# Small side loads of the first adjacency pieces on the scalar engine's DMA queue, into a new SBUF tile with its own semaphore

A Trainium2 kernel in raw Bass, reviewed for correctness before it was run.

## The reference

~~~python
import numpy as np
import jax
import jax.numpy as jnp
def _softmax(x, axis=-1):
    return jax.nn.softmax(x, axis=axis)
def _gelu(x):
    return jax.nn.gelu(x, approximate=True)
def _silu(x):
    return jax.nn.silu(x)
def _sigmoid(x):
    return jax.nn.sigmoid(x)
def _layernorm(x, axis=-1, eps=1e-05):
    m = jnp.mean(x, axis=axis, keepdims=True)
    v = jnp.var(x, axis=axis, keepdims=True)
    return (x - m) / jnp.sqrt(v + eps)
def _scatter_add(tgt, idx, src, axis=0):
    return tgt.at[idx].add(src)
def _segment_sum(src, seg, n):
    return jax.ops.segment_sum(src, seg, n)
kernel_name = 'mk_adj_preln_d1_adj_r2_30725a'
def setup_inputs(seed: int=0):
    np.random.seed(seed)
    _w = jnp.asarray
    def _rec_inputs():
        import jax
        import jax.numpy as jnp
        _gk = jax.random.key(seed)
        x = -0.0005207 + 1.001 * jax.random.normal(jax.random.fold_in(_gk, 1), (8192, 128), jnp.float32)
        _a = jax.random.bernoulli(jax.random.fold_in(_gk, 2), 0.00195312, (8192, 8192))
        _a = jnp.logical_or(_a, jnp.swapaxes(_a, -1, -2))
        _a = jnp.logical_or(_a, jnp.eye(8192, dtype=bool))
        _af = _a.astype(jnp.float32)
        _af = _af * jax.random.uniform(jax.random.fold_in(_gk, 3), (8192, 8192), jnp.float32, 0.05, 1)
        adj = _af
        return (x, adj)
    x, adj = _rec_inputs()
    def _L0_gnn_setup():
        import jax, jax.numpy as jnp
        import numpy as np
        ALPHA = 0.1
        N, F = (8192, 128)
        key = jax.random.key(seed)
        k1, k2, k3 = jax.random.split(key, 3)
        x = jax.random.normal(k1, (N, F), dtype=jnp.float32)
        adj = jax.random.uniform(k2, (N, N), dtype=jnp.float32)
        h = jax.random.normal(k3, (N, F), dtype=jnp.float32)
        return {'x': x, 'adj': adj, 'h': h}
    _L0_gnn_all = _L0_gnn_setup()
    _L0_gnn_in = {k: v for k, v in _L0_gnn_all.items() if k in ('h',)}
    del _L0_gnn_all
    return {'x': x, 'adj': adj, 'L0_gnn_h': _L0_gnn_in['h']}
def reference(x, adj, L0_gnn_h):
    import jax
    import jax.numpy as jnp
    def _L0_gnn_ref(x, adj, h):
        import jax, jax.numpy as jnp
        import numpy as np
        ALPHA = 0.1
        N, F = (8192, 128)
        return (1.0 - ALPHA) * (adj @ x) + ALPHA * h
    h = jnp.maximum(_layernorm(x, axis=-1), 0.0)
    x = x + _L0_gnn_ref(h, adj, L0_gnn_h)
    return x
_drawn_inputs = setup_inputs
def setup_inputs(seed=0):
    import zlib
    import numpy as np
    out = dict(_drawn_inputs(seed))
    spreads = {}
    factors = {'L0_gnn_h': 3.787}
    for name, (base, spread) in spreads.items():
        noise = np.random.default_rng([zlib.crc32(name.encode()), seed]).standard_normal(out[name].shape)
        drawn = base * np.exp(spread * noise) if base else spread * noise
        out[name] = jnp.asarray(drawn.astype(out[name].dtype))
    for name, factor in factors.items():
        out[name] = (out[name] * factor).astype(out[name].dtype)
    return out
~~~

## The kernel before

This version passed the check below.

~~~python
from contextlib import ExitStack
import concourse.bass as bass
from concourse import mybir
N, F = 8192, 128
P = 128
BLOCKS = N // P
SEG = 512
CHUNKS = N // SEG
QUAD = 4
PIECE = QUAD * SEG
ALPHA = 0.1
EPS = 1e-5
WIDE = 8
QUADS = WIDE // QUAD
WIDE_PIECES = BLOCKS * QUADS
TALL_PIECES = BLOCKS // QUAD
PIECES = WIDE_PIECES + (CHUNKS - WIDE) * TALL_PIECES
NATIVE = QUADS
RAW_SLOTS, SPLIT_SLOTS = 6, 3
EARLY, EARLY_LOW = 24, 6
PARTS = {_q: 2 for _q in range(EARLY)}
LOW_PARTS = {_q: 2 for _q in range(EARLY_LOW)}
PART = PIECE // 2
UNIT = 4
UNITS = BLOCKS // UNIT
X_RING, H_RING = 6, 4
GROUPS = [(0, 1), (1, UNIT)] + [(_b, _b + UNIT) for _b in range(UNIT, BLOCKS, UNIT)]
LOAD_X_AT = {4: 1}
STATS_AT, AGGREGATE_AT, SHIFT_AT = {3: list(range(UNIT, 2 * UNIT))}, {3: 2}, {4: 2}
SCALE_AT, HIGH_H_AT, LOW_H_AT = {5: (1, 0), 6: (1, 1)}, {6: 1}, {7: 1}
for _u in range(2, UNITS):
    _d = UNIT * QUADS * _u - 11
    LOAD_X_AT[_d] = _u
    for _k in range(UNIT):
        STATS_AT[_d + _k] = [_u * UNIT + _k]
    AGGREGATE_AT[_d + 4] = SHIFT_AT[_d + 5] = _u + 1
    SCALE_AT[_d + 7], SCALE_AT[_d + 8] = (_u, 0), (_u, 1)
    HIGH_H_AT[_d + 9] = LOW_H_AT[_d + 10] = _u
FINISH = [(0, WIDE_PIECES), (1, WIDE_PIECES + 3)]
for _j in range(1, CHUNKS - WIDE):
    FINISH.append((WIDE + _j - 1, WIDE_PIECES + TALL_PIECES * _j + 1))
    if _j + 1 < WIDE:
        FINISH.append((_j + 1, WIDE_PIECES + TALL_PIECES * _j + 8))
FINISH.append((CHUNKS - 1, PIECES))
FINISH_AT = {at: n for n, (_, at) in enumerate(FINISH)}
TURN_OF = {c: n for n, (c, _) in enumerate(FINISH)}
RES_RING = 8
RES_LOAD_AT, RES_SUM_AT = {}, {}
for _n, (_, _at) in enumerate(FINISH):
    RES_LOAD_AT[44 + 10 * _n if _n < RES_RING else _at - 9] = _n
    RES_SUM_AT[45 + 10 * _n if _n < RES_RING else _at - 8] = _n
WARM_UP = 15
def parts(q):
    n = PARTS.get(q, 1)
    width = PIECE // n
    return [(i, slice(i * width, (i + 1) * width)) for i in range(n)]
def split_through(q, i=None):
    own = PARTS.get(q, 1) if i is None else i + 1
    return sum(PARTS.get(k, 1) for k in range(NATIVE, q)) + own
def low_parts(q):
    n = LOW_PARTS.get(q, 1)
    width = PIECE // n
    return [(i, slice(i * width, (i + 1) * width)) for i in range(n)]
def low_through(q, i=None):
    own = LOW_PARTS.get(q, 1) if i is None else i + 1
    return sum(LOW_PARTS.get(k, 1) for k in range(NATIVE, q)) + own
def part_of(q, seg):
    return seg * PARTS.get(q, 1) // QUAD
def low_part_of(q, seg):
    return seg * LOW_PARTS.get(q, 1) // QUAD
def pieces_of_chunk(c):
    if c < WIDE:
        return WIDE_PIECES - QUADS + c // QUAD + 1
    return WIDE_PIECES + (c - WIDE + 1) * TALL_PIECES
def build(nc, x, adj_early, adj_wide, adj_tall, res, out):
    fp32, fp32r, bf16 = mybir.dt.float32, mybir.dt.float32r, mybir.dt.bfloat16
    ALU = mybir.AluOpType
    ACT = mybir.ActivationFunctionType
    ctx = ExitStack()
    with ctx:
        def sb(name, shape, dt=fp32):
            return ctx.enter_context(nc.sbuf_tensor(name, shape, dt))
        def sem(name):
            return ctx.enter_context(nc.semaphore(name))
        h_hi = sb("h_hi", [P, BLOCKS, F], fp32r)
        h_lo = sb("h_lo", [P, BLOCKS, F], fp32r)
        raw = sb("raw", [P, RAW_SLOTS, PIECE])
        a_hi = sb("a_hi", [P, SPLIT_SLOTS, PIECE], fp32r)
        a_lo = sb("a_lo", [P, SPLIT_SLOTS, PIECE], fp32r)
        x_sb = sb("x_sb", [P, X_RING * UNIT, F])
        h_full = sb("h_full", [P, H_RING * UNIT, F])
        res_sb = sb("res_sb", [P, 2, SEG])
        residual = sb("residual", [P, RES_RING, SEG])
        finished = sb("finished", [P, 2, SEG])
        stats = sb("stats", [P, BLOCKS, 6])
        mean_var = sb("mean_var", [P, BLOCKS, 2])
        var_eps = sb("var_eps", [P, BLOCKS])
        exponent = sb("exponent", [P, UNIT])
        rstd = sb("rstd", [P, BLOCKS])
        shift = sb("shift", [P, BLOCKS])
        warm = sb("warm", [P, SEG // 2], bf16)
        acc = ctx.enter_context(nc.psum_tensor("acc", [P, WIDE, SEG], fp32))
        x_landed = [sem(f"x_landed{n}") for n in range(UNITS + 1)]
        part_landed = [[sem(f"part_landed{s}_{i}") for i in range(2)] for s in range(RAW_SLOTS)]
        raw_landed = [sem(f"raw_landed{s}") for s in range(RAW_SLOTS)]
        res_landed = sem("res_landed")
        stored = [sem(f"stored{s}") for s in range(2)]
        warm_ready = sem("warm_ready")
        exponent_ready = sem("exponent_ready")
        stats_ready = sem("stats_ready")
        mean_var_ready = sem("mean_var_ready")
        var_eps_ready = sem("var_eps_ready")
        rstd_ready = sem("rstd_ready")
        positive_ready = sem("positive_ready")
        scale_ready = sem("scale_ready")
        first_h_ready = sem("first_h_ready")
        h_full_ready = sem("h_full_ready")
        h_hi_ready = sem("h_hi_ready")
        h_lo_ready = sem("h_lo_ready")
        hi_ready = sem("hi_ready")
        lo_ready = sem("lo_ready")
        piece_used = sem("piece_used")
        residual_ready = sem("residual_ready")
        finished_ready = sem("finished_ready")
        def landed_turn(q):
            return sum(1 for k in range(q % RAW_SLOTS, q + 1, RAW_SLOTS) if (k in PARTS) == (q in PARTS))
        def wait_landed(engine, q, i):
            if q in PARTS:
                engine.wait_ge(part_landed[q % RAW_SLOTS][i], 16 * landed_turn(q))
            else:
                engine.wait_ge(raw_landed[q % RAW_SLOTS], 16 * landed_turn(q))
        def in_x(k):
            return k % (X_RING * UNIT)
        def in_h(k):
            return k % (H_RING * UNIT)
        block = ctx.enter_context(nc.Block())
        @block.sync
        def _(sp):
            def load_x(n, a, b):
                if a >= X_RING * UNIT:
                    sp.wait_ge(h_full_ready, a // UNIT - X_RING + 1)
                sp.dma_start(x_sb[:, in_x(a):in_x(a) + b - a, :], x[:, a:b, :]).then_inc(x_landed[n], 16)
            def load_piece(q):
                if q >= RAW_SLOTS + NATIVE:
                    sp.wait_ge(lo_ready, low_through(q - RAW_SLOTS))
                elif q >= RAW_SLOTS:
                    sp.wait_ge(piece_used, q - RAW_SLOTS + 1)
                for i, cols in parts(q):
                    if q in PARTS:
                        source = adj_early[q, i, :, :]
                    elif q < WIDE_PIECES:
                        source = adj_wide[q - EARLY, :, :]
                    else:
                        source = adj_tall[q - WIDE_PIECES, :, :]
                    landed = part_landed[q % RAW_SLOTS][i] if q in PARTS else raw_landed[q % RAW_SLOTS]
                    sp.dma_start(raw[:, q % RAW_SLOTS, cols], source).then_inc(landed, 16)
            def load_residual(n):
                if n:
                    sp.wait_ge(residual_ready, n)
                sp.dma_start(res_sb[:, :, :], res[FINISH[n][0], :, :, :]).then_inc(res_landed, 16)
            def store(n):
                sp.wait_ge(finished_ready, n + 1)
                sp.dma_start(out[FINISH[n][0], :, :], finished[:, n % 2, :]).then_inc(stored[n % 2], 16)
            load_x(0, 0, 1)
            load_piece(0)
            load_x(1, 1, UNIT)
            for q in range(1, PIECES):
                if q in LOAD_X_AT:
                    u = LOAD_X_AT[q]
                    load_x(u + 1, u * UNIT, (u + 1) * UNIT)
                load_piece(q)
                if q in RES_LOAD_AT:
                    load_residual(RES_LOAD_AT[q])
                if q - RAW_SLOTS - 1 in FINISH_AT:
                    store(FINISH_AT[q - RAW_SLOTS - 1])
            last = len(FINISH) - 1
            sp.wait_ge(finished_ready, last + 1)
            sp.dma_start(out[FINISH[last][0], :, 0:SEG // 2],
                         finished[:, last % 2, 0:SEG // 2]).then_inc(stored[last % 2], 16)
            sp.wait_ge(finished_ready, last + 2)
            sp.dma_start(out[FINISH[last][0], :, SEG // 2:SEG],
                         finished[:, last % 2, SEG // 2:SEG]).then_inc(stored[last % 2], 16)
            sp.wait_ge(stored[(last + 1) % 2], 16 * ((last + 1) // 2))
            sp.wait_ge(stored[last % 2], 16 * (last // 2 + 2))
        @block.gpsimd
        def _(pool):
            nc.gpsimd.memset(warm[:, :], 0.0).then_inc(warm_ready, 1)
            nc.gpsimd.memset(exponent[:, :], -0.5).then_inc(exponent_ready, 1)
            pool.wait_ge(exponent_ready, 1)
            for g, (a, b) in enumerate(GROUPS):
                pool.wait_ge(var_eps_ready, g + 1)
                nc.gpsimd.tensor_tensor(rstd[:, a:b], var_eps[:, a:b], exponent[:, 0:b - a],
                                        ALU.pow).then_inc(rstd_ready, 1)
        @block.scalar
        def _(act):
            def scale_h(blocks):
                for k in blocks:
                    last = nc.scalar.activation(h_full[:, in_h(k), :], x_sb[:, in_x(k), :], ACT.Relu,
                                                bias=shift[:, k:k + 1], scale=rstd[:, k:k + 1])
                return last
            def high_h(u):
                act.wait_ge(h_full_ready, u + 1)
                a, at = u * UNIT, in_h(u * UNIT)
                nc.scalar.activation(h_hi[:, a:a + UNIT, :], h_full[:, at:at + UNIT, :],
                                     ACT.Copy).then_inc(h_hi_ready, 1)
            def scale_unit(u, half):
                a = u * UNIT + 2 * half
                if half == 0:
                    g = next(g for g, (first, end) in enumerate(GROUPS) if first <= a < end)
                    act.wait_ge(scale_ready, g)
                    if u >= H_RING:
                        act.wait_ge(h_lo_ready, u - H_RING + 1)
                last = scale_h(range(a, a + 2))
                if half == 1:
                    last.then_inc(h_full_ready, 1)
            act.wait_ge(scale_ready, 1)
            scale_h(range(1, UNIT)).then_inc(h_full_ready, 1)
            act.wait_ge(first_h_ready, 1)
            high_h(0)
            for q in range(NATIVE, PIECES):
                for i, cols in parts(q):
                    wait_landed(act, q, i)
                    if i == 0 and q >= NATIVE + SPLIT_SLOTS:
                        act.wait_ge(piece_used, q - SPLIT_SLOTS + 1)
                    nc.scalar.activation(a_hi[:, q % SPLIT_SLOTS, cols], raw[:, q % RAW_SLOTS, cols],
                                         ACT.Copy).then_inc(hi_ready, 1)
                if q in SCALE_AT:
                    scale_unit(*SCALE_AT[q])
                if q in HIGH_H_AT:
                    high_h(HIGH_H_AT[q])
        @block.vector
        def _(dve):
            def statistics(k):
                return nc.vector.bn_stats(stats[:, k, :], x_sb[:, in_x(k), :])
            def wait_x(k):
                if k % UNIT == 0 and k:
                    dve.wait_ge(x_landed[k // UNIT + 1], 16)
            def aggregate(g):
                a, b = GROUPS[g]
                dve.wait_ge(stats_ready, g + 1)
                for k in range(a, b):
                    last = nc.vector.bn_aggr(mean_var[:, k, :], stats[:, k, :])
                last.then_inc(mean_var_ready, 1)
                dve.wait_ge(mean_var_ready, g + 1)
                nc.vector.tensor_scalar(var_eps[:, a:b], mean_var[:, a:b, 1], EPS, None,
                                        ALU.add).then_inc(var_eps_ready, 1)
            def make_shift(g):
                a, b = GROUPS[g]
                dve.wait_ge(rstd_ready, g + 1)
                nc.vector.scalar_tensor_tensor(out=shift[:, a:b], in0=mean_var[:, a:b, 0], scalar=-1.0,
                                               in1=rstd[:, a:b], op0=ALU.mult,
                                               op1=ALU.mult).then_inc(scale_ready, 1)
            def low_h(u):
                a, at = u * UNIT, in_h(u * UNIT)
                dve.wait_ge(h_hi_ready, u + 1)
                nc.vector.tensor_tensor(h_lo[:, a:a + UNIT, :], h_full[:, at:at + UNIT, :],
                                        h_hi[:, a:a + UNIT, :].bitcast(fp32), ALU.subtract).then_inc(h_lo_ready, 1)
            def low_a(q):
                for i, cols in low_parts(q):
                    dve.wait_ge(hi_ready, split_through(q, i if q in LOW_PARTS else None))
                    if i == 0 and q >= NATIVE + SPLIT_SLOTS:
                        dve.wait_ge(piece_used, q - SPLIT_SLOTS + 1)
                    nc.vector.tensor_tensor(a_lo[:, q % SPLIT_SLOTS, cols], raw[:, q % RAW_SLOTS, cols],
                                            a_hi[:, q % SPLIT_SLOTS, cols].bitcast(fp32),
                                            ALU.subtract).then_inc(lo_ready, 1)
            def add_residual(n):
                dve.wait_ge(res_landed, 16 * (n + 1))
                if n >= RES_RING:
                    dve.wait_ge(finished_ready, n - RES_RING + 1)
                nc.vector.scalar_tensor_tensor(out=residual[:, n % RES_RING, :], in0=res_sb[:, 1, :], scalar=ALPHA,
                                               in1=res_sb[:, 0, :], op0=ALU.mult,
                                               op1=ALU.add).then_inc(residual_ready, 1)
            def finish(n, cols):
                c = FINISH[n][0]
                if cols.start == 0:
                    dve.wait_ge(residual_ready, n + 1)
                    dve.wait_ge(piece_used, pieces_of_chunk(c))
                    if n >= 2:
                        dve.wait_ge(stored[n % 2], 16 * (n // 2))
                nc.vector.scalar_tensor_tensor(out=finished[:, n % 2, cols], in0=acc[:, c % WIDE, cols],
                                               scalar=1.0 - ALPHA, in1=residual[:, n % RES_RING, cols],
                                               op0=ALU.mult, op1=ALU.add).then_inc(finished_ready, 1)
            dve.wait_ge(x_landed[0], 16)
            statistics(0).then_inc(stats_ready, 1)
            aggregate(0)
            nc.vector.tensor_scalar(x_sb[:, 0, :], x_sb[:, 0, :], mean_var[:, 0, 0:1], 0.0, ALU.subtract,
                                    ALU.max).then_inc(positive_ready, 1)
            dve.wait_ge(positive_ready, 1)
            dve.wait_ge(rstd_ready, 1)
            nc.vector.tensor_scalar(h_full[:, 0, :], x_sb[:, 0, :], rstd[:, 0:1], None,
                                    ALU.mult).then_inc(first_h_ready, 1)
            dve.wait_ge(x_landed[1], 16)
            for k in range(1, UNIT):
                last = statistics(k)
            last.then_inc(stats_ready, 1)
            aggregate(1)
            make_shift(1)
            low_h(0)
            for q in range(NATIVE, PIECES):
                low_a(q)
                for k in STATS_AT.get(q, []):
                    wait_x(k)
                    last = statistics(k)
                    if any(k == end - 1 for _, end in GROUPS):
                        last.then_inc(stats_ready, 1)
                if q in AGGREGATE_AT:
                    aggregate(AGGREGATE_AT[q])
                if q in SHIFT_AT:
                    make_shift(SHIFT_AT[q])
                if q in LOW_H_AT:
                    low_h(LOW_H_AT[q])
                if q in FINISH_AT:
                    finish(FINISH_AT[q], slice(0, SEG))
                if q in RES_SUM_AT:
                    add_residual(RES_SUM_AT[q])
            last = len(FINISH) - 1
            finish(last, slice(0, SEG // 2))
            finish(last, slice(SEG // 2, SEG))
        @block.tensor
        def _(pe):
            pe.wait_ge(warm_ready, 1)
            for _ in range(WARM_UP):
                nc.tensor.matmul(acc[:, WIDE - 1, 0:SEG // 2], warm[:, 0:P], warm[:, :], start=True, stop=True)
            pe.wait_ge(first_h_ready, 1)
            for q in range(NATIVE):
                for j in range(QUAD):
                    wait_landed(pe, q, part_of(q, j))
                    last = nc.tensor.matmul(acc[:, q * QUAD + j, :], h_full[:, 0, :],
                                            raw[:, q, j * SEG:(j + 1) * SEG], start=True, stop=False)
                last.then_inc(piece_used, 1)
            for q in range(NATIVE, WIDE_PIECES):
                k, quad, slot = q // QUADS, q % QUADS, q % SPLIT_SLOTS
                fresh = quad == 0 and (k == 1 or k % UNIT == 0)
                if fresh:
                    pe.wait_ge(h_hi_ready, k // UNIT + 1)
                for j in range(QUAD):
                    cols = slice(j * SEG, (j + 1) * SEG)
                    pe.wait_ge(hi_ready, split_through(q, part_of(q, j)))
                    nc.tensor.matmul(acc[:, quad * QUAD + j, :], h_hi[:, k, :], a_hi[:, slot, cols],
                                     start=False, stop=False)
                if fresh:
                    pe.wait_ge(h_lo_ready, k // UNIT + 1)
                for j in range(QUAD):
                    cols = slice(j * SEG, (j + 1) * SEG)
                    nc.tensor.matmul(acc[:, quad * QUAD + j, :], h_lo[:, k, :], a_hi[:, slot, cols],
                                     start=False, stop=False)
                for j in range(QUAD):
                    cols = slice(j * SEG, (j + 1) * SEG)
                    pe.wait_ge(lo_ready, low_through(q, low_part_of(q, j)))
                    last = nc.tensor.matmul(acc[:, quad * QUAD + j, :], h_hi[:, k, :], a_lo[:, slot, cols],
                                            start=False, stop=(k == BLOCKS - 1))
                last.then_inc(piece_used, 1)
            for q in range(WIDE_PIECES, PIECES):
                c, p = WIDE + (q - WIDE_PIECES) // TALL_PIECES, (q - WIDE_PIECES) % TALL_PIECES
                slot, bank = q % SPLIT_SLOTS, acc[:, c % WIDE, :]
                if p == 0:
                    pe.wait_ge(finished_ready, TURN_OF[c % WIDE] + 1)
                pe.wait_ge(hi_ready, split_through(q))
                for b in range(QUAD):
                    k, cols = p * QUAD + b, slice(b * SEG, (b + 1) * SEG)
                    nc.tensor.matmul(bank, h_hi[:, k, :], a_hi[:, slot, cols], start=(k == 0), stop=False)
                    nc.tensor.matmul(bank, h_lo[:, k, :], a_hi[:, slot, cols], start=False, stop=False)
                pe.wait_ge(lo_ready, low_through(q))
                for b in range(QUAD):
                    k, cols = p * QUAD + b, slice(b * SEG, (b + 1) * SEG)
                    last = nc.tensor.matmul(bank, h_hi[:, k, :], a_lo[:, slot, cols], start=False,
                                            stop=(k == BLOCKS - 1))
                last.then_inc(piece_used, 1)
def kernel(x, adj, L0_gnn_h):
    import numpy as np
    import concourse.bacc as bacc
    from concourse.bass_utils import run_bass_kernel_spmd
    x, adj, h0 = np.asarray(x), np.asarray(adj), np.asarray(L0_gnn_h)
    wide = WIDE * SEG
    adj_wide = np.ascontiguousarray(
        adj[:wide].reshape(QUADS, QUAD, SEG, BLOCKS, P).transpose(3, 0, 4, 1, 2)
    ).reshape(WIDE_PIECES, P, PIECE)
    adj_early = np.ascontiguousarray(adj_wide[:EARLY].reshape(EARLY, P, 2, PART).transpose(0, 2, 1, 3))
    adj_tall = np.ascontiguousarray(
        adj[wide:].reshape(CHUNKS - WIDE, SEG, TALL_PIECES, QUAD, P).transpose(0, 2, 4, 3, 1)
    ).reshape(PIECES - WIDE_PIECES, P, PIECE)
    x_t = x.reshape(CHUNKS, SEG, F).transpose(0, 2, 1)
    h0_t = h0.reshape(CHUNKS, SEG, F).transpose(0, 2, 1)
    arrays = {
        "x_dram": np.ascontiguousarray(x.reshape(BLOCKS, P, F).transpose(1, 0, 2)),
        "early_dram": adj_early,
        "wide_dram": np.ascontiguousarray(adj_wide[EARLY:]),
        "tall_dram": adj_tall,
        "res_dram": np.ascontiguousarray(np.stack([x_t, h0_t], axis=2)),
    }
    nc = bacc.Bacc("TRN2", target_bir_lowering=False, num_devices=1)
    ins = [nc.dram_tensor(name, a.shape, mybir.dt.from_np(a.dtype), kind="ExternalInput").ap()
           for name, a in arrays.items()]
    out = nc.dram_tensor("out_dram", (CHUNKS, F, SEG), mybir.dt.float32, kind="ExternalOutput").ap()
    build(nc, *ins, out)
    result = run_bass_kernel_spmd(nc, [arrays], core_ids=[0]).results[0]["out_dram"]
    return np.ascontiguousarray(result.reshape(CHUNKS, F, SEG).transpose(0, 2, 1)).reshape(N, F)
~~~

## The change

The change adds a small SBUF tile, `heads`, and has the Activation queue fetch the first eight columns of both halves of adjacency pieces 0, 1 and 2 at the start of the scalar program. The loads go out while the scalar engine would otherwise be waiting for the first shift values. They run beside the bulk loads on the sync queue and report to a semaphore of their own. The arithmetic and the existing hand-offs between engines stay as they were.

~~~diff
--- before.py
+++ after.py
@@ -98,15 +98,17 @@
         exponent = sb("exponent", [P, UNIT])
         rstd = sb("rstd", [P, BLOCKS])
         shift = sb("shift", [P, BLOCKS])
         warm = sb("warm", [P, SEG // 2], bf16)
+        heads = sb("heads", [P, 6, 8])
         acc = ctx.enter_context(nc.psum_tensor("acc", [P, WIDE, SEG], fp32))
         x_landed = [sem(f"x_landed{n}") for n in range(UNITS + 1)]
         part_landed = [[sem(f"part_landed{s}_{i}") for i in range(2)] for s in range(RAW_SLOTS)]
         raw_landed = [sem(f"raw_landed{s}") for s in range(RAW_SLOTS)]
         res_landed = sem("res_landed")
         stored = [sem(f"stored{s}") for s in range(2)]
         warm_ready = sem("warm_ready")
+        heads_landed = sem("heads_landed")
         exponent_ready = sem("exponent_ready")
         stats_ready = sem("stats_ready")
         mean_var_ready = sem("mean_var_ready")
         var_eps_ready = sem("var_eps_ready")
@@ -212,8 +214,11 @@
                         act.wait_ge(h_lo_ready, u - H_RING + 1)
                 last = scale_h(range(a, a + 2))
                 if half == 1:
                     last.then_inc(h_full_ready, 1)
+            for q in range(3):
+                act.dma_start(heads[:, 2 * q:2 * q + 2, :], adj_early[q, :, :, 0:8].rearrange("i p n -> p i n")
+                              ).then_inc(heads_landed, 16)
             act.wait_ge(scale_ready, 1)
             scale_h(range(1, UNIT)).then_inc(h_full_ready, 1)
             act.wait_ge(first_h_ready, 1)
             high_h(0)
~~~

## The check

The check is the build for the chip, then a run in the instruction-level simulator with its race detector on. The run must end, and the outputs must be finite and agree with the reference within bounds. The ways it can end:

A. it passes
B. a data race: two accesses to the same memory (SBUF, PSUM or DRAM) that nothing orders, a PSUM bank conflict among them
C. a semaphore race: a wait that different increments can meet, or an increment or clear that is not ordered with a wait and can change what the wait sees
D. deadlock or hang: instructions wait on each other for ever, whether the build finds the cycle, the simulator stops, or the run times out
E. NaN or inf turns up in an output or on the way
F. wrong values: finite, but they differ from the reference by more than the check allows
G. a read of memory that was never written or still holds another tile's data, or an access out of bounds
H. the build refuses the kernel: no space, an operand or instruction that the hardware rules do not allow, or a check of the builder such as low-precision accumulation
I. the chip stops the program with an error

## The review, before the run

**What changed.** One SBUF tensor `heads` [128, 6, 8] fp32, one semaphore `heads_landed`, and three `act.dma_start` calls placed before `act.wait_ge(scale_ready, 1)`. No instruction reads `heads` and nothing waits on `heads_landed`. The risks are therefore space, operand legality, overlap, and what an unawaited DMA does at the end.

**SBUF space (tightest number).** Bytes per partition:
- `h_hi` and `h_lo`: 65536.
- `raw`: 49152.
- `a_hi` and `a_lo`: 49152.
- `x_sb` 12288, `h_full` 8192, `res_sb` 4096, `residual` 16384, `finished` 4096.
- `stats` 1536, `mean_var` 512, `var_eps` 256, `exponent` 16, `rstd` 256, `shift` 256, `warm` 512.

That makes 212240 before the change. `heads` adds 6·8·4 = 192, giving 212432, or 212448 if `exponent` is rounded up to 32 bytes. The Trainium skill's SBUF page gives about 208 KiB usable on trn2, which is 212992. About 540 bytes remain. A few built-in constants of 32 bytes each would still fit, but this margin is thin.

**Semaphores.** 17 `x_landed`, 12 `part_landed`, 6 `raw_landed`, `res_landed`, 2 `stored`, 17 single ones and the new one make 56, far below 256.

**Shapes and bounds.** `adj_early` is (24, 2, 128, 1024). `adj_early[q, :, :, 0:8]` is [2, 128, 8], and `rearrange("i p n -> p i n")` makes it [128, 2, 8]. The destination `heads[:, 2 * q:2 * q + 2, :]` is also [128, 2, 8], and q = 2 ends at row 6 of 6. Both sides are fp32, so there is no cast, which matters because a casting DMA must come from GpSimd. The partition comes from dim 0 on the SBUF side. The permutation is on the DRAM side, and the last dimension is contiguous, in runs of 32 bytes. That is slow per byte but legal. Each DMA has 256 runs over 16 engines, far from any descriptor limit.

**Issuing engine.** ACT is a hardware-DGE issuer like SP, so a plain copy from it is allowed.

**Data races.** The three destinations are rows 0–1, 2–3 and 4–5, which are disjoint. `heads` is its own allocation, live until the `ExitStack` closes, so it shares no bytes with another tile. The source in DRAM is also read by `load_piece(0..2)`, and both sides only read. No PSUM bank is touched.

**Semaphore race.** Three DMAs in flight add 16 each to `heads_landed`. Sharing a semaphore is dangerous when a wait can be met by a mixture of increments, and here there is no wait. No existing semaphore receives a new increment, so `split_through`, `low_through`, `landed_turn` and the `piece_used` counts are unchanged.

**Deadlock.** The new DMAs carry no wait. ACT issues them and goes on to `scale_ready`, whose producers (DVE `make_shift(1)`, GpSimd `rstd`) do not depend on ACT's later work. SP's loads do not depend on `heads`.

**End of program.** SP's last waits cover all stores: 16·8 on `stored[0]` and 16·9 on `stored[1]`. `heads_landed` reaches 48 with no consumer. The DMAs are issued at the very start, before hundreds of adjacency pieces, so they land long before the end. The remaining doubt is whether a closing semaphore clear or a detector objects to an increment that no wait orders. The code contains no such clear.

**Uninitialised reads and numerics.** `heads` is written and never read. Every matmul, activation and vector operand is as before, so the outputs should match the previous version's.

**Least trusted place.** The unawaited `.then_inc(heads_landed, 16)`, followed by the SBUF margin. Neither gives a concrete failure.

Chances: A 84%, B 3%, C 4%, D 1%, E 0.5%, F 0.5%, G 1%, H 5%, I 1%.

Forecast: A

## The result

The version failed with a semaphore race.

~~~text
SemaphoreRace: The program ends on core 0 but no engine of the core is ordered after these semaphore increments. Wait for each on core 0 before the program ends (a plain Pool drain also waits for Pool's own DMAs):
  semaphore $139 heads_landed: Activation (I-717) (incremented it to 16), Activation (I-718) (incremented it to 32), Activation (I-719) (incremented it to 48)
~~~

## The repair

A later version passed the same check. Against the failing version:

~~~diff
--- before.py
+++ after.py
@@ -218,6 +218,7 @@
             for q in range(3):
                 act.dma_start(heads[:, 2 * q:2 * q + 2, :], adj_early[q, :, :, 0:8].rearrange("i p n -> p i n")
                               ).then_inc(heads_landed, 16)
+            act.wait_ge(heads_landed, 48)
             act.wait_ge(scale_ready, 1)
             scale_h(range(1, UNIT)).then_inc(h_full_ready, 1)
             act.wait_ge(first_h_ready, 1)
~~~

## Why

**The fault.** The change starts three loads from the Activation queue and counts them on a new semaphore: `for q in range(3):` with `act.dma_start(heads[:, 2 * q:2 * q + 2, :], ...)` and `.then_inc(heads_landed, 16)`. No line on any engine waits on `heads_landed`. A DMA runs on after its issuing engine has moved on, so ACT's next line, `act.wait_ge(scale_ready, 1)`, says nothing about whether the loads have landed.

**How the message comes about.** Three trips of 16 give 16, 32 and 48. These are the three values that the tool prints for I-717, I-718 and I-719. At the end of the program the checker looks for some engine of the core that is ordered after each increment. For `heads_landed` it finds none, and it reports all three.

Nothing else supplies the order indirectly. SP's last lines are `sp.wait_ge(stored[(last + 1) % 2], 16 * ((last + 1) // 2))` and `sp.wait_ge(stored[last % 2], 16 * (last // 2 + 2))`. With `last` = 15 they wait for 128 and 144. Those are the stores' own semaphores, and they say nothing about loads that ACT issued. The Trainium skill's page "DMA: Bandwidth & Descriptors" says that completion is not first-in first-out even per issuing engine, and that the completion semaphore is the ordering a kernel has. That the loads are issued early makes them likely to land early, but likely is not ordered. The allowance that the message makes for a plain Pool drain covers Pool's own DMAs, and these belong to Activation.

The rest of the kernel keeps the rule. `x_landed` and `res_landed` are waited on by DVE, `part_landed` by ACT and the tensor engine, `raw_landed` by ACT, and `stored` by DVE and at the end by SP. The message accordingly names `heads_landed` alone.

**The repair.** One line is added after the loop: `act.wait_ge(heads_landed, 48)`. The value 48 is the whole sum, so the wait can pass only when all three loads have delivered their full counts. A wait for 16 or 32 would not name particular loads, since all three share one semaphore. ACT is then ordered after every increment before its program goes on to its end.

This cures the fault that was reported, and does more than quiet the check: the loads are now known to be complete before the program ends. It does not give them a use, because `heads` is still read by nothing. The loop, the tile shape, the `rearrange` and the SBUF space are the same in the failing and the passing version, so none of them is at fault.

**Not settled.** The place of the wait, ahead of `act.wait_ge(scale_ready, 1)`, is one choice. The same wait at the end of the ACT program would also put ACT after the increments and would stall it less at the start (not run). Removing the three loads, their semaphore and the tile would remove the report as well, since no consumer exists: that gives back the version before the change, which passed the check. No run shows what the early wait costs in time.

## On a chip

No chip run is shown, and the output values would probably be unharmed, since the code never reads `heads` and the loads are issued at the start of a long program. What the skill's DMA page supports is that the ordering a kernel has on a DMA is its completion semaphore, whose full count means that the data has landed; harm from a load still in flight after the program ends, to whatever uses that SBUF or semaphore next, is inference.

## The review in hindsight

The review named the right line, "The unawaited `.then_inc(heads_landed, 16)`", as the least trusted place, then gave the semaphore race 4% and chose A.

The step that went wrong is "The DMAs are issued at the very start, before hundreds of adjacency pieces, so they land long before the end." This puts likely timing in the place of an order. The earlier step, "here there is no wait", was taken as a reason for safety: it rules out a wait met by mixed increments, but the missing wait is itself the fault. The review also narrowed its doubt to a closing clear and dropped it with "The code contains no such clear", without settling the other half of its own sentence, the increment that no wait orders.

The code offered a sign before any run. SP closes with two waits on `stored`, although no instruction reads the stored data afterwards, so the kernel was already waiting for DMAs purely because the program ends. A search of every `then_inc` target for a matching `wait_ge` would have left `heads_landed` alone without one.

The checks of space, shapes and overlap were borne out by the repaired version, which passed with all of that unchanged; it also ended without a hang, though with one wait more.

## What to carry to other kernels

When a change adds a DMA, pair its semaphore with a wait for the full sum, ordered before any engine that reads the data, and on some engine even if nothing reads it: here the checker required an engine ordered after each increment before the program ended. Early issue and a long program after it are not an order, and here the waits on the stores' semaphores do not cover the loads. With several DMAs in flight together on one semaphore, wait for the total (three times 16 is 48 here), because a smaller count does not say which of them has landed.
